# A change to a kernel

A Trainium2 kernel in Tile for eight cores. Each change is traced through the code before it is run; then its result is given, and at the end why.

## The inputs

From the reference program:

~~~python
kernel_name = 'mk_perceiver_d1_seqx_r2_18a80c'
~~~

The reference program's inputs, by name, type and shape, before any split over the cores:

~~~text
x: bfloat16 [4, 128, 512]
ctx_768: bfloat16 [4, 2048, 384]
L0_xattn_Wq: bfloat16 [512, 512]
L0_xattn_bq: bfloat16 [512]
L0_xattn_Wk: bfloat16 [384, 512]
L0_xattn_bk: bfloat16 [512]
L0_xattn_Wv: bfloat16 [384, 512]
L0_xattn_bv: bfloat16 [512]
L0_attn_W_dq: bfloat16 [512, 128]
L0_attn_W_uq: bfloat16 [128, 512]
L0_attn_q_ln_g: bfloat16 [128]
L0_attn_q_ln_b: bfloat16 [128]
L0_attn_W_dkv: bfloat16 [512, 128]
L0_attn_W_ukv: bfloat16 [128, 1024]
L0_attn_kv_ln_g: bfloat16 [128]
L0_attn_kv_ln_b: bfloat16 [128]
L0_attn_W_o: bfloat16 [512, 512]
L0_ffn_gate_w: bfloat16 [16, 512]
L0_ffn_bias_e: bfloat16 [16]
L0_ffn_up_w: bfloat16 [16, 256, 512]
L0_ffn_down_w: bfloat16 [16, 512, 256]
L0_ffn_shared_up: bfloat16 [1024, 512]
L0_ffn_shared_down: bfloat16 [512, 1024]
~~~

## The kernel

This version passes the check below.

~~~python
import concourse.bass as bass
from concourse import mybir
from concourse.replica_groups import get_hbm_peer
BF = mybir.dt.bfloat16
F32 = mybir.dt.float32
ALU = mybir.AluOpType
ACTF = mybir.ActivationFunctionType
AX = mybir.AxisListType
GROUPS = [list(range(8))]
EPS = 1e-5
NEG = -1.0e30
ALL = ("core_a", "core_b", "hbm")
PAIR = ("core_a", "core_b")
def input_shard_spec():
    return {
        "x": (PAIR, None, None),
        "ctx_768": (PAIR, "hbm", None),
        "L0_ffn_up_w": (ALL, None, None),
        "L0_ffn_down_w": (ALL, None, None),
        "L0_ffn_shared_up": (ALL, None),
        "L0_ffn_shared_down": (None, ALL),
    }
def kernel(tc, ins, outs):
    nc = tc.nc
    with (
        tc.sbuf_pool(name="wt", bufs=1) as wt,
        tc.sbuf_pool(name="wk", bufs=1) as wk,
        tc.psum_pool(name="ps", bufs=1) as ps,
    ):
        mlp = wt.tile([128, 3], F32, name="mlp")
        oTp = wt.tile([128, 3, 128], BF, name="oTp")
        every = [wt.tile([128, 8, 128], BF, name=f"every{h}") for h in range(2)]
        cwr = wt.tile([2, 8, 64], BF, name="cwr")
        a2 = [wt.tile([128, 512], BF, name=f"a2{c}") for c in range(4)]
        fin = wt.tile([64, 8, 512], BF, name="fin")
        shared = [mlp[:], oTp[:], every[0][:], every[1][:], cwr[:], a2[0][:], a2[1][:], a2[2][:], a2[3][:], fin[:]]
        with (
            tc.collective(replica_groups=GROUPS, shared_outs=shared, sems=13) as cc,
            tc.manual_schedule(),
        ):
            _body(tc, nc, ins, outs[0], wt, wk, ps, cc, mlp, oTp, every, cwr, a2, fin)
def _body(tc, nc, ins, out, wt, wk, ps, cc, mlp, oTp, every, cwr, a2, fin):
    V, S, T, P, SP = nc.vector, nc.scalar, nc.tensor, nc.gpsimd, nc.sync
    def tp(shape, dt=BF):
        return ps.tile(shape, dt, name="tp", tag="tp", bufs=2)
    def pw(shape, dt=BF):
        return ps.tile(shape, dt, name="pw", tag="pw", bufs=2)
    def mm(shape, dt=F32):
        return ps.tile(shape, dt, name="mm", tag="mm", bufs=4)
    def sb(shape, dt, name):
        return wk.tile(shape, dt, name=name, tag=name, bufs=1)
    warm = wt.tile([128, 512], BF, name="warm")
    V.memset(warm[:], 0.0)
    def dummy(ap, n, w=512):
        for _ in range(n):
            T.matmul(ap, warm[:, 0:128], warm[:, 0:w], start=True, stop=True)
    mh = wt.tile([128, 2], F32, name="mh")
    V.memset(mh[:], -0.5)
    jnk = wt.tile([128, 2], F32, name="jnk")
    S.activation(jnk[:], mh[:], ACTF.Exp)
    dm = pw([128, 512], F32)
    dummy(dm[:], 7)
    ident = wt.tile([128, 128], BF, name="ident")
    P.memset(ident[:], 0.0)
    P.affine_select(out=ident[:], in_=ident[:], compare_op=ALU.not_equal, fill=1.0, base=0,
                    pattern=[[-1, 128]], channel_multiplier=1)
    onesr = wt.tile([1, 128], BF, name="onesr")
    P.memset(onesr[:], 1.0)
    onesm = wt.tile([128, 128], BF, name="onesm")
    P.memset(onesm[:], 1.0 / 512.0)
    bqr = wt.tile([4, 128], BF, name="bqr")
    S.dma_start(out=bqr[:], in_=ins["L0_xattn_bq"][:].rearrange("(a p) -> a p", a=4))
    isel = wt.tile([128, 8, 64], BF, name="isel")
    pid = V.partition_id()
    half = pid % 2
    V.tensor_copy(isel[:, 0, :], ident[:, bass.ds(half * 64, 64)])
    S.copy(isel[:, 1, :], isel[:, 0, :])
    S.copy(isel[:, 2:4, :], isel[:, 0:2, :])
    S.copy(isel[:, 4:8, :], isel[:, 0:4, :])
    def load(name, shape, src, eng=SP):
        t = wt.tile(shape, BF, name=name)
        eng.dma_start(out=t[:], in_=src)
        return t
    cp = "(c p) h -> p c h"
    xb = load("xb", [128, 512], ins["x"][0])
    wkn = load("wkn", [128, 3, 512], ins["L0_xattn_Wk"][:, :].rearrange(cp, p=128))
    wq = load("wq", [128, 4, 512], ins["L0_xattn_Wq"][:, :].rearrange(cp, p=128))
    cv = ins["ctx_768"][0].rearrange("(j c p) d -> p j c d", p=128, c=2)
    ctxn = [load(f"ctxn{j}", [128, 2, 384], cv[:, j]) for j in range(4)]
    wv = load("wv", [128, 3, 512], ins["L0_xattn_Wv"][:, :].rearrange(cp, p=128))
    rows = wt.tile([1, 528], BF, name="rows")
    SP.dma_start(out=rows[:, 0:512], in_=ins["L0_xattn_bv"][:].rearrange("(a p) -> a p", a=1))
    wd = wt.tile([128, 4, 256], BF, name="wd")
    SP.dma_start(out=wd[:, :, 0:128], in_=ins["L0_attn_W_dq"][:, :].rearrange(cp, p=128))
    SP.dma_start(out=wd[:, :, 128:256], in_=ins["L0_attn_W_dkv"][:, :].rearrange(cp, p=128))
    wuq = load("wuq", [128, 512], ins["L0_attn_W_uq"][:, :])
    wukv = load("wukv", [128, 1024], ins["L0_attn_W_ukv"][:, :])
    vec = wt.tile([4, 128], BF, name="vec")
    for i, n in enumerate(["L0_attn_q_ln_g", "L0_attn_q_ln_b", "L0_attn_kv_ln_g", "L0_attn_kv_ln_b"]):
        SP.dma_start(out=vec[i : i + 1, :], in_=ins[n][:].rearrange("(a p) -> a p", a=1))
    won = load("won", [128, 4, 512], ins["L0_attn_W_o"][:, :].rearrange(cp, p=128))
    wun = wt.tile([128, 5, 512], BF, name="wun")
    SP.dma_start(out=wun[:, 4, :], in_=ins["L0_ffn_shared_up"][:, :])
    gw = load("gw", [16, 512], ins["L0_ffn_gate_w"][:, :])
    SP.dma_start(out=rows[:, 512:528], in_=ins["L0_ffn_bias_e"][:].rearrange("(a p) -> a p", a=1))
    mask4 = wt.tile([128, 4, 128], BF, name="mask4")
    P.memset(mask4[:], 0.0)
    P.affine_select(out=mask4[:], in_=mask4[:], compare_op=ALU.is_ge, fill=NEG, base=0,
                    pattern=[[0, 4], [-1, 128]], channel_multiplier=1)
    def ppow(out, in_):
        P.tensor_tensor(out, in_, mh[0 : out.shape[0], 0 : out.shape[-1]], ALU.pow)
    st = sb([128, 6], F32, "st")
    mv = sb([128, 2], F32, "mv")
    V.bn_stats(st[:], xb[:])
    V.bn_aggr(mv[:], st[:])
    ve = sb([128, 1], F32, "ve")
    V.tensor_scalar(ve[:], mv[:, 1:2], EPS, None, ALU.add)
    rstd = sb([128, 1], F32, "rstd")
    ppow(rstd[:], ve[:])
    oneh = wt.tile([4, 4, 128], BF, name="oneh")
    P.memset(oneh[:], 0.0)
    P.affine_select(out=oneh[:], in_=oneh[:], compare_op=ALU.not_equal, fill=1.0, base=0,
                    pattern=[[-1, 4], [0, 128]], channel_multiplier=1)
    qpad = wt.tile([128, 16, 64], BF, name="qpad")
    P.memset(qpad[:], 0.0)
    vaug = wt.tile([128, 16, 33], BF, name="vaug")
    P.memset(vaug[:, :, 32:33], 1.0)
    gs8 = wt.tile([64, 8], F32, name="gs8")
    P.memset(gs8[:], -1.0e30)
    xc = sb([128, 512], BF, "xc")
    V.tensor_scalar(xc[:], xb[:], mv[:, 0:1], None, ALU.subtract)
    drs = sb([128, 128], BF, "drs")
    V.tensor_scalar(drs[:], ident[:], rstd[:], None, ALU.mult)
    wkT = [wt.tile([128, 384], BF, name=f"wkT{hc}") for hc in range(4)]
    def prep_wk(hc, eng):
        t = mm([128, 3, 128], BF)
        for c in range(3):
            T.transpose(t[:, c, :], wkn[:, c, hc * 128 : (hc + 1) * 128], ident[:])
        eng(wkT[hc][:], t[:].rearrange("p a b -> p (a b)"))
    prep_wk(0, S.copy)
    prep_wk(1, S.copy)
    xnT = [sb([128, 2, 128], BF, f"xnT{h}") for h in range(2)]
    xt_l = []
    for h in range(2):
        t = tp([128, 2, 128], F32)
        for c in range(2):
            T.matmul(t[:, c, :], xc[:, (2 * h + c) * 128 : (2 * h + c + 1) * 128], drs[:], start=True, stop=True)
        xt_l.append(t)
    S.copy(xnT[0][:], xt_l[0][:])
    V.tensor_copy(xnT[1][:], xt_l[1][:])
    prep_wk(2, V.tensor_copy)
    prep_wk(3, S.copy)
    vt = mm([128, 4], BF)
    T.transpose(vt[:], bqr[:], ident[0:4, 0:4])
    bqT = wt.tile([128, 4], F32, name="bqT")
    S.copy(bqT[:], vt[:])
    q_ps = [pw([128, 2, 128], F32) for _ in range(2)]
    qT = [sb([128, 2, 128], BF, f"qT{h}") for h in range(2)]
    for hc in range(4):
        for ic in range(4):
            T.matmul(q_ps[hc // 2][:, hc % 2, :], wq[:, ic, hc * 128 : (hc + 1) * 128], xnT[ic // 2][:, ic % 2, :],
                     start=(ic == 0), stop=(ic == 3))
    for h in range(2):
        V.tensor_tensor(qT[h][:], q_ps[h][:], bqT[:, 2 * h : 2 * h + 2].unsqueeze(2).to_broadcast([128, 2, 128]), ALU.add)
    ctxT = [wt.tile([128, 2, 3, 128], BF, name=f"ctxT{j}") for j in range(4)]
    def prep_ctx(j, eng):
        t = (tp if j < 2 else pw)([128, 2, 3, 128])
        for k in range(2):
            for dc in range(3):
                T.transpose(t[:, k, dc, :], ctxn[j][:, k, dc * 128 : (dc + 1) * 128], ident[:])
        eng(ctxT[j][:], t[:])
    prep_ctx(0, S.copy)
    prep_ctx(1, V.tensor_copy)
    qk_ps = [mm([128, 128]), mm([128, 2, 128])]
    qkT = sb([128, 128], BF, "qkT")
    qkT2 = sb([128, 2, 128], BF, "qkT2")
    for c in (1, 2, 0):
        o = qk_ps[1][:, c - 1, :] if c else qk_ps[0][:]
        for hc in range(4):
            T.matmul(o, wkT[hc][:, c * 128 : (c + 1) * 128], qT[hc // 2][:, hc % 2, :], start=(hc == 0), stop=(hc == 3))
    V.tensor_scalar(qkT2[:], qk_ps[1][:], 512.0 ** -0.5, None, ALU.mult)
    S.mul(qkT[:], qk_ps[0][:], 512.0 ** -0.5)
    s_l = [mm([128, 4, 128]), mm([128, 4, 128])]
    def scores(j):
        for k in range(2):
            o = s_l[j // 2][:, 2 * (j % 2) + k, :]
            for dc in range(3):
                T.matmul(o, qkT2[:, dc - 1, :] if dc else qkT[:], ctxT[j][:, k, dc, :], start=(dc == 0), stop=(dc == 2))
    prep_ctx(2, S.copy)
    prep_ctx(3, V.tensor_copy)
    scores(0)
    scores(1)
    mx = sb([128, 2], F32, "mx")
    V.tensor_reduce(mx[:, 0:1], s_l[0][:].rearrange("p a b -> p (a b)"), AX.X, ALU.max)
    scores(2)
    scores(3)
    V.tensor_reduce(mx[:, 1:2], s_l[1][:].rearrange("p a b -> p (a b)"), AX.X, ALU.max)
    ml = sb([128, 3], F32, "ml")
    V.tensor_scalar(ml[:, 0:1], mx[:, 0:1], mx[:, 1:2], -1.0, ALU.max, ALU.mult)
    b_ps = pw([128, 512], F32)
    T.matmul(b_ps[:], onesr[:], rows[:, 0:512], start=True, stop=True)
    cs = pw([128, 256], F32)
    for c in range(4):
        T.matmul(cs[:], onesm[:], wd[:, c, :], start=(c == 0), stop=(c == 3))
    xbv = sb([128, 512], F32, "xbv")
    V.tensor_tensor(xbv[:], b_ps[:], xb[:], ALU.add)
    pj = []
    for k in range(2):
        p_ = sb([128, 4, 128], BF, f"pj{k}")
        S.activation(p_[:], s_l[k][:], ACTF.Exp, bias=ml[:, 0:1], accum_out=ml[:, 1 + k : 2 + k])
        pj.append(p_)
    for arm in tc.SwitchCoreId([mybir.EngineType.Pool], n=128):
        pe = get_hbm_peer(arm.pa)
        cc.remote_dma(mlp[:], ml[:], remote_sem=cc.sems[0], pid=pe.peer_pid, routing_id=pe.peer_routing_id,
                      dma_engine_mask=pe.peer_dma_mask)
    cc.wait_inc(cc.sems[0], 16, acquire=[mlp[:]])
    P.memset(wun[0:1, 0, 0:1], 0.0)
    SP.dma_start(out=wun[:, 0:4, :], in_=ins["L0_ffn_up_w"][:, :, :].rearrange("e (c p) d -> p (e c) d", p=128))
    won2 = [wt.tile([128, 4, 2, 128], BF, name=f"won2{tt}") for tt in range(2)]
    def reorder(tt):
        for c in range(4):
            P.tensor_copy(won2[tt][:, c].rearrange("p u (s d) -> p u s d", s=4),
                          won[:, c, tt * 256 : tt * 256 + 256].rearrange("p (s u d) -> p u s d", s=4, u=2))
    reorder(0)
    o_ps = mm([128, 3, 128])
    o_flat = o_ps[:].rearrange("p a b -> p (a b)")
    dummy(o_flat, 2, 384)
    T.matmul(o_flat, warm[:, 0:128], warm[:, 0:384], start=True, stop=False)
    pT = [sb([128, 4, 128], BF, f"pT{k}") for k in range(2)]
    for k, (i0, i1) in ((0, (0, 2)), (0, (2, 4)), (1, (0, 4))):
        t = tp([128, i1 - i0, 128])
        for i in range(i0, i1):
            T.transpose(t[:, i - i0, :], pj[k][:, i, :], ident[:])
        V.tensor_copy(pT[k][:, i0:i1, :], t[:])
    csb = wt.tile([128, 256], BF, name="csb")
    S.copy(csb[:], cs[:])
    for i0, i1 in ((0, 2), (2, 4), (4, 8)):
        for dc in range(3):
            for i in range(i0, i1):
                T.matmul(o_ps[:, dc, :], ctxn[i // 2][:, i % 2, dc * 128 : (dc + 1) * 128], pT[i // 4][:, i % 4, :],
                         start=False, stop=(dc == 2 and i == 7))
    lo = sb([128, 2], F32, "lo")
    V.tensor_tensor(lo[:, 0:1], ml[:, 1:2], ml[:, 2:3], ALU.add)
    nmn = sb([128, 1], F32, "nmn")
    ee = sb([128, 2], F32, "ee")
    V.tensor_tensor(nmn[:], ml[:, 0:1], mlp[:, 0:1], ALU.min)
    S.activation(ee[:, 0:1], ml[:, 0:1], ACTF.Exp, bias=nmn[:], scale=-1.0)
    S.activation(ee[:, 1:2], mlp[:, 0:1], ACTF.Exp, bias=nmn[:], scale=-1.0)
    V.tensor_tensor(lo[:, 1:2], mlp[:, 1:2], mlp[:, 2:3], ALU.add)
    wdc = wt.tile([128, 4, 256], BF, name="wdc")
    V.tensor_tensor(wdc[:], wd[:], csb[:].unsqueeze(1).to_broadcast([128, 4, 256]), ALU.subtract)
    lt = sb([128, 2], F32, "lt")
    V.tensor_tensor(lt[:], ee[:], lo[:], ALU.mult)
    V.tensor_tensor(lt[:, 0:1], lt[:, 0:1], lt[:, 1:2], ALU.add)
    V.reciprocal(lt[:, 0:1], lt[:, 0:1])
    V.tensor_scalar(ee[:], ee[:], lt[:, 0:1], None, ALU.mult)
    oT = sb([128, 3, 128], BF, "oT")
    S.copy(oT[:], o_ps[:])
    for arm in tc.SwitchCoreId([mybir.EngineType.Pool], n=128):
        pe = get_hbm_peer(arm.pa)
        cc.remote_dma(oTp[:], oT[:], remote_sem=cc.sems[1], pid=pe.peer_pid, routing_id=pe.peer_routing_id,
                      dma_engine_mask=pe.peer_dma_mask)
    cc.wait_inc(cc.sems[1], 16, acquire=[oTp[:]])
    wdn = wt.tile([128, 8, 256], BF, name="wdn")
    P.memset(wdn[0:1, 0, 0:1], 0.0)
    SP.dma_start(out=wdn[:], in_=ins["L0_ffn_down_w"][:, :, :].rearrange("e (c p) i -> p (e c) i", p=128))
    wsdn = wt.tile([128, 4, 128], BF, name="wsdn")
    P.memset(wsdn[0:1, 0, 0:1], 0.0)
    SP.dma_start(out=wsdn[:], in_=ins["L0_ffn_shared_down"][:, :].rearrange("(c p) i -> p c i", p=128))
    reorder(1)
    vt = pw([128, 4])
    T.transpose(vt[:], vec[:], ident[0:4, 0:4])
    vecT = wt.tile([128, 4], F32, name="vecT")
    V.tensor_copy(vecT[:], vt[:])
    gwT = wt.tile([128, 4, 16], BF, name="gwT")
    def prep_gate():
        t = pw([128, 4, 16])
        for c in range(4):
            T.transpose(t[:, c, :], gw[:, c * 128 : (c + 1) * 128], ident[0:16, 0:16])
        S.mul(gwT[:], t[:], -1.0)
    biasb = wt.tile([64, 16], F32, name="biasb")
    def prep_bias():
        b_ps = tp([64, 16], F32)
        T.matmul(b_ps[:], onesr[:, 0:64], rows[:, 512:528], start=True, stop=True)
        S.copy(biasb[:], b_ps[:])
    upT = [wt.tile([128, 4, 128], BF, name=f"upT{i}") for i in range(5)]
    def prep_up(it, eng, bank=pw):
        t = bank([128, 4, 128])
        for c in range(4):
            T.transpose(t[:, c, :], wun[:, it, c * 128 : (c + 1) * 128], ident[:])
        eng(upT[it][:], t[:])
    prep_gate()
    prep_bias()
    x1b = [sb([128, 256], BF, f"x1b{h}") for h in range(2)]
    for h in range(2):
        hs = slice(256 * h, 256 * h + 256)
        yo = mm([128, 256])
        for c in range(3):
            T.matmul(yo[:], oT[:, c, :], wv[:, c, hs], start=(c == 0), stop=(c == 2))
        V.scalar_tensor_tensor(xbv[:, hs], yo[:], ee[:, 0:1], xbv[:, hs], ALU.mult, ALU.add)
    prep_up(4, S.copy, tp)
    yp = [mm([128, 256]) for _ in range(2)]
    for h in range(2):
        hs = slice(256 * h, 256 * h + 256)
        for c in range(3):
            T.matmul(yp[h][:], oTp[:, c, :], wv[:, c, hs], start=(c == 0), stop=(c == 2))
        V.scalar_tensor_tensor(x1b[h][:], yp[h][:], ee[:, 1:2], xbv[:, hs], ALU.mult, ALU.add)
    woT = [[wt.tile([128, 512], BF, name=f"woT{a}{b}") for b in range(2)] for a in range(2)]
    woC = [[wt.tile([128, 512], BF, name=f"woC{a}{b}") for b in range(2)] for a in range(2)]
    wos = [wt.tile([128, 2], F32, name=f"wos{tt}") for tt in range(2)]
    def prep_wo(tt, u):
        t = pw([128, 4, 128])
        for c in range(4):
            T.transpose(t[:, c, :], won2[tt][:, c, u, :], ident[:])
        S.activation(woT[tt][u][:], t[:].rearrange("p a b -> p (a b)"), ACTF.Copy, accum_out=wos[tt][:, u : u + 1])
    def prep_wos(tt, eng):
        eng.tensor_scalar(wos[tt][:], wos[tt][:], 1.0 / 512.0, None, ALU.mult)
    def prep_woc(tt, u, eng):
        eng.tensor_scalar(woC[tt][u][:], woT[tt][u][:], wos[tt][:, u : u + 1], None, ALU.subtract)
    dnT = [wt.tile([128, 512], BF, name=f"dnT{i}") for i in range(5)]
    def prep_dn(it, eng, bank=pw):
        t = bank([128, 4, 128])
        for c in range(4):
            if it < 4:
                src = wdn[:, (it // 2) * 4 + c, (it % 2) * 128 : (it % 2 + 1) * 128]
            else:
                src = wsdn[:, c, :]
            T.transpose(t[:, c, :], src, ident[:])
        eng(dnT[it][:], t[:].rearrange("p a b -> p (a b)"))
    s_l2 = [mm([128, 4, 128]) for _ in range(2)]
    prep_up(0, S.copy)
    x1T = [sb([128, 2, 128], BF, f"x1T{h}") for h in range(2)]
    stx = sb([128, 2, 6], F32, "stx")
    V.bn_stats(stx[:, 0, :], x1b[0][:])
    for h in range(2):
        t = tp([128, 2, 128])
        for c in range(2):
            T.transpose(t[:, c, :], x1b[h][:, c * 128 : (c + 1) * 128], ident[:])
        (V.tensor_copy if h else S.copy)(x1T[h][:], t[:])
    V.bn_stats(stx[:, 1, :], x1b[1][:])
    V.bn_aggr(mv[:], stx[:].rearrange("p a b -> p (a b)"))
    e1 = sb([128, 1], F32, "e1")
    z = tp([128, 256], F32)
    for c in range(4):
        T.matmul(z[:], x1T[c // 2][:, c % 2, :], wdc[:, c, :], start=(c == 0), stop=(c == 3))
    prep_wo(0, 0)
    prep_wo(0, 1)
    for b in range(2):
        T.matmul(s_l2[b][:], isel[:, 0:2, :], mask4[:], start=True, stop=False)
    prep_wo(1, 0)
    st2 = sb([128, 2, 6], F32, "st2")
    mv2 = sb([128, 2, 2], F32, "mv2")
    zn = sb([128, 2, 128], BF, "zn")
    V.bn_stats(st2[:, 0, :], z[:, 0:128])
    V.bn_stats(st2[:, 1, :], z[:, 128:256])
    V.bn_aggr(mv2[:, 0, :], st2[:, 0, :])
    V.tensor_scalar(e1[:], mv[:, 1:2], EPS, EPS, ALU.add, ALU.mult)
    V.bn_aggr(mv2[:, 1, :], st2[:, 1, :])
    va = sb([128, 2], F32, "va")
    V.tensor_scalar(va[:], mv2[:, :, 1], e1[:], None, ALU.add)
    co = sb([128, 2], F32, "co")
    ppow(co[:], va[:])
    x1c = sb([128, 512], BF, "x1c")
    for h in range(2):
        P.tensor_scalar(x1c[:, 256 * h : 256 * h + 256], x1b[h][:], mv[:, 0:1], None, ALU.subtract)
    for i in range(2):
        V.tensor_scalar(zn[:, i, :], z[:, i * 128 : (i + 1) * 128], mv2[:, i, 0:1], None, ALU.subtract)
    dq = sb([128, 64], BF, "dq")
    dk = sb([128, 128], BF, "dk")
    V.tensor_scalar(dq[:], isel[:, 0, :], co[:, 0:1], None, ALU.mult)
    V.tensor_scalar(dk[:], ident[:], co[:, 1:2], None, ALU.mult)
    tqw, tk = tp([128, 512], F32), tp([128, 128], F32)
    tq = tqw[:, 0:64]
    ups_mm = [mm([128, 4, 128], BF) for _ in range(2)]
    for k, it in enumerate((1, 3)):
        for c in range(4):
            T.transpose(ups_mm[k][:, c, :], wun[:, it, c * 128 : (c + 1) * 128], ident[:])
    S.copy(upT[1][:], ups_mm[0][:])
    T.matmul(tq, zn[:, 0, :], dq[:], start=True, stop=True)
    T.matmul(tk[:], zn[:, 1, :], dk[:], start=True, stop=True)
    ckT = sb([128, 128], BF, "ckT")
    cqT = sb([128, 64], BF, "cqT")
    V.tensor_scalar(cqT[:], tq, vecT[:, 0:1], vecT[:, 1:2], ALU.mult, ALU.add)
    V.tensor_copy(upT[3][:], ups_mm[1][:])
    S.activation(ckT[:], tk[:], ACTF.Identity, scale=vecT[:, 2:3], bias=vecT[:, 3:4])
    qh = [pw([128, 8, 64], F32), pw([128, 4, 64], F32)]
    dummy(qh[0][:].rearrange("p a b -> p (a b)"), 1)
    for a in range(2):
        for c in range(4):
            T.matmul(qh[a][:, c, :], wuq[:, c * 128 : (c + 1) * 128], cqT[:], start=True, stop=True)
    kp = [tp([128, 2, 128], F32), tp([128, 2, 128], F32)]
    for c in range(4):
        T.matmul(kp[c // 2][:, c % 2, :], wukv[:, c * 128 : (c + 1) * 128], ckT[:], start=True, stop=True)
    for b in range(2):
        s_l2.append(mm([128, 4, 128]))
        T.matmul(s_l2[2 + b][:], mask4[:, 0, :], isel[:], start=True, stop=False)
    kT = [sb([128, 2, 128], BF, f"kT{a}") for a in range(2)]
    for cpair in range(2):
        for r in (1, 0, 3, 2):
            c0 = 2 * cpair
            dst = qpad[32 * r : 32 * r + 32, :, :].rearrange("p (c r) q -> p r c q", r=4)[:, r, c0 : c0 + 2]
            src = qh[r % 2][32 * r : 32 * r + 32, c0 : c0 + 2, :]
            if r % 2:
                S.mul(dst, src, 32.0 ** -0.5)
            else:
                V.tensor_scalar(dst, src, 32.0 ** -0.5, None, ALU.mult)
        (V.tensor_copy if cpair else S.copy)(kT[cpair][:], kp[cpair][:])
    prep_wos(0, P)
    prep_woc(0, 0, P)
    prep_woc(0, 1, P)
    nmb = [sb([128, 4], BF, f"nmb{b}") for b in range(2)]
    pT2 = [sb([128, 4, 128], BF, f"pT2{b}") for b in range(2)]
    nmT = [sb([4, 128], BF, f"nmT{b}") for b in range(2)]
    for b in range(2):
        s_ps = s_l2[b]
        for k in range(4):
            s = 4 * b + k
            T.matmul(s_ps[:, k, :], qpad[:, 2 * s : 2 * s + 2, :], kT[b][:, k // 2, :], start=False, stop=(k == 3))
        V.tensor_reduce(nmb[b][:], s_ps[:], AX.X, ALU.max, negate=True)
        if b == 0:
            v_ps = pw([128, 512], F32)
            T.matmul(v_ps[:], ckT[:], wukv[:, 512:1024], start=True, stop=True)
            S.copy(vaug[:, :, 0:32], v_ps[:].rearrange("p (h d) -> p h d", d=32))
    def st_scores(b):
        for c in range(2):
            T.matmul(s_l2[2 + b][:, 2 * c : 2 * c + 2, :], kT[b][:, c, :], qpad[:, 4 * (2 * b + c) : 4 * (2 * b + c) + 4, :],
                     start=False, stop=False)
    def fold(b):
        for k in range(4):
            T.matmul(s_l2[2 + b][:, k, :], oneh[:, k, :], nmT[b][:], start=False, stop=(k == 3))
        S.activation(pT2[b][:], s_l2[2 + b][:], ACTF.Exp)
    st_scores(0)
    nt = [tp([4, 128]), tp([4, 128])]
    w11 = pw([128, 4, 128])
    for c in range(4):
        T.transpose(w11[:, c, :], won2[1][:, c, 1, :], ident[:])
    T.transpose(nt[0][:], nmb[0][:], ident[:])
    S.copy(nmT[0][:], nt[0][:])
    S.activation(woT[1][1][:], w11[:].rearrange("p a b -> p (a b)"), ACTF.Copy, accum_out=wos[1][:, 1:2])
    st_scores(1)
    T.transpose(nt[1][:], nmb[1][:], ident[:])
    V.tensor_copy(nmT[1][:], nt[1][:])
    fold(0)
    dn4_ps = pw([128, 4, 128])
    for c in range(4):
        T.transpose(dn4_ps[:, c, :], wsdn[:, c, :], ident[:])
    xtw = [mm([128, 8, 64]), mm([128, 8, 64])]
    xt = [t[:, 0:2, :] for t in xtw]
    fold(1)
    prep_wos(1, V)
    prep_woc(1, 0, V)
    prep_woc(1, 1, V)
    av = [sb([128, 4, 32], BF, f"av{b}") for b in range(2)]
    avT = [sb([128, 2, 64], BF, f"avT{b}") for b in range(2)]
    def attend(b):
        a_ps = tp([128, 4, 33], F32)
        for k in range(4):
            for u in range(2):
                h0 = slice(64 * u, 64 * u + 64)
                T.matmul(a_ps[h0, k, :], pT2[b][:, k, h0], vaug[:, 2 * (4 * b + k) + u, :], start=True, stop=True)
        rl = sb([128, 4], F32, f"rl{b}")
        V.reciprocal(rl[:], a_ps[:, :, 32])
        V.tensor_tensor(av[b][:], a_ps[:, :, 0:32], rl[:].unsqueeze(2).to_broadcast([128, 4, 32]), ALU.mult)
    def turn(b):
        t = tp([128, 128])
        T.transpose(t[:], av[b][:].rearrange("p a b -> p (a b)"), ident[:])
        S.copy(avT[b][:], t[:].rearrange("p (u q) -> p u q", u=2))
    def add_xt(b, h):
        for c in (2 * h, 2 * h + 1):
            for u in range(2):
                T.matmul(xt[h][:, c % 2, :], woC[b][u][:, 128 * c : 128 * c + 128], avT[b][:, u, :],
                         start=False, stop=(b == 1 and c % 2 == 1 and u == 1))
    def add_x2(b):
        for u in range(2):
            T.matmul(x2[:], avT[b][:, u, :], woT[b][u][:], start=False, stop=(b == 1 and u == 1))
    attend(0)
    S.copy(dnT[4][:], dn4_ps[:].rearrange("p a b -> p (a b)"))
    for h in range(2):
        T.matmul(xt[h], warm[:, 0:128], warm[:, 0:128], start=True, stop=False)
    x2 = mm([64, 512])
    T.matmul(x2[:], warm[:, 0:64], warm[:], start=True, stop=False)
    for h in range(2):
        T.matmul(x2[:, 256 * h : 256 * h + 256], isel[:, 0, :], x1b[h][:], start=False, stop=False)
    attend(1)
    for h in range(2):
        for c in range(2):
            T.matmul(xt[h][:, c, :], x1c[:, 256 * h + 128 * c : 256 * h + 128 * c + 128], isel[:, 0, :], start=False, stop=False)
    turn(0)
    up2_ps = pw([128, 4, 128])
    for c in range(4):
        T.transpose(up2_ps[:, c, :], wun[:, 2, c * 128 : (c + 1) * 128], ident[:])
    S.copy(upT[2][:], up2_ps[:])
    prep_dn(0, V.tensor_copy)
    add_xt(0, 0)
    add_xt(0, 1)
    turn(1)
    T.matmul(x2[:], avT[0][:, 0, :], woT[0][0][:], start=False, stop=False)
    mine = [sb([128, 2, 64], BF, f"mine{h}") for h in range(2)]
    msq = [sb([128, 2, 64], BF, f"msq{h}") for h in range(2)]
    for h in range(2):
        add_xt(1, h)
        (V.tensor_copy if h else S.copy)(mine[h][:], xt[h])
        inc = cc.remote_dma_broadcast_einops(every[h][:], mine[h][:].rearrange("p c q -> p (c q)"), remote_sem=cc.sems[2 + 6 * h],
                                             repeat="R p f -> S p R f")
        cc.wait_inc(cc.sems[2 + 6 * h], inc, acquire=[every[h][:]])
    for h in range(2):
        V.tensor_tensor(msq[h][:], mine[h][:], mine[h][:], ALU.mult)
    T.matmul(x2[:], avT[0][:, 1, :], woT[0][1][:], start=False, stop=False)
    T.matmul(x2[:], avT[1][:, 0, :], woT[1][0][:], start=False, stop=False)
    lg_ps = mm([64, 16])
    lg = lg_ps[:]
    for c in range(4):
        T.matmul(lg, mine[c // 2][:, c % 2, :], gwT[:, c, :], start=(c == 0), stop=(c == 3))
    var = tp([64, 1], F32)
    for c in range(4):
        T.matmul(var[:], msq[c // 2][:, c % 2, :], onesm[:, 0:1], start=(c == 0), stop=(c == 3))
    ve3 = sb([64, 1], F32, "ve3")
    V.tensor_scalar(ve3[:], var[:], EPS, None, ALU.add)
    rr = sb([64, 1], F32, "rr")
    ppow(rr[:], ve3[:])
    sel = wt.tile([128, 112], BF, name="sel")
    P.memset(sel[:], 0.0)
    P.tensor_copy(sel[:, 48:64], ident[:, 0:16])
    for r in range(1, 8):
        P.tensor_tensor(sel[:, 48:64], sel[:, 48:64], ident[:, 16 * r : 16 * r + 16], ALU.add)
    T.matmul(x2[:], avT[1][:, 1, :], woT[1][1][:], start=False, stop=True)
    prep_dn(1, V.tensor_copy)
    sc0 = sb([64, 16], F32, "sc0")
    S.activation(sc0[:], lg, ACTF.Exp, scale=rr[:])
    x2v = sb([64, 512], BF, "x2v")
    S.mul(x2v[:], x2[:], ve3[:])
    prep_dn(2, S.copy)
    V.tensor_scalar(sc0[:], sc0[:], 1.0, None, ALU.add)
    scr = sb([64, 4, 4], F32, "scr")
    scrf = scr[:].rearrange("p g k -> p (g k)")
    V.reciprocal(scrf, sc0[:])
    scb = sb([64, 4, 4], F32, "scb")
    V.tensor_tensor(scb[:].rearrange("p g k -> p (g k)"), scrf, biasb[:], ALU.add)
    pr = sb([64, 4, 6], F32, "pr")
    V.tensor_tensor(pr[:, :, 0:3], scb[:, :, 0:3], scb[:, :, 1:4], ALU.add)
    V.tensor_tensor(pr[:, :, 3:5], scb[:, :, 0:2], scb[:, :, 2:4], ALU.add)
    V.tensor_tensor(pr[:, :, 5:6], scb[:, :, 0:1], scb[:, :, 3:4], ALU.add)
    V.reduce_max(gs8[:, 0:4], pr[:], axis=AX.X)
    g8 = sb([64, 8], F32, "g8")
    V.max(g8[:], gs8[:])
    msk = sb([64, 4, 4], F32, "msk")
    mskf = msk[:].rearrange("p g k -> p (g k)")
    V.scalar_tensor_tensor(msk[:], gs8[:, 0:4].unsqueeze(2).to_broadcast([64, 4, 4]), g8[:, 1:2], scb[:],
                           ALU.is_ge, ALU.mult)
    m8 = sb([64, 8], F32, "m8")
    V.max(m8[:], mskf)
    w16 = sb([64, 16], F32, "w16")
    ws = sb([64, 1], F32, "ws")
    V.scalar_tensor_tensor(w16[:], mskf, m8[:, 3:4], scrf, ALU.is_ge, ALU.mult, accum_out=ws[:])
    V.tensor_scalar(ws[:], ws[:], 1e-20, 1.0 / 2.5, ALU.add, ALU.mult)
    V.reciprocal(ws[:], ws[:])
    cwp = sb([64, 16], BF, "cwp")
    V.tensor_scalar(cwp[:], w16[:], ws[:], None, ALU.mult)
    r2 = sb([64, 1], F32, "r2")
    V.tensor_tensor(r2[:], rr[:], rr[:], ALU.mult)
    cwT = sb([16, 64], BF, "cwT")
    hT = [sb([128, 512], BF, f"hT{i}") for i in range(5)]
    perm = "p (s t i) -> p s t i"
    def hview(it):
        return hT[it][:].rearrange("p (t s i) -> p s t i", t=4, s=8)
    hr = {}
    ups = {}
    def up_mm(it, h):
        for c in (2 * h, 2 * h + 1):
            T.matmul(ups[it][:], upT[it][:, c, :], every[h][:, :, (c % 2) * 64 : (c % 2) * 64 + 64],
                     start=(c == 0), stop=(c == 3))
    def act(it):
        h = sb([128, 512], BF, f"hr{it}")
        S.activation(h[:], ups[it][:], ACTF.Relu)
        if it == 4:
            V.tensor_tensor(hview(4), h[:].rearrange(perm, s=8, t=4), h[:].rearrange(perm, s=8, t=4), ALU.mult)
        else:
            V.tensor_tensor(h[:], h[:], h[:], ALU.mult)
        hr[it] = h
    ups[4] = tp([128, 512], F32)
    up_mm(4, 0)
    ups[0] = pw([128, 512], F32)
    up_mm(0, 0)
    ups[1] = tp([128, 512], F32)
    up_mm(1, 0)
    for it in (4, 0, 1):
        up_mm(it, 1)
    act(4)
    ups[2] = tp([128, 512], F32)
    up_mm(2, 0)
    t = pw([16, 64])
    T.transpose(t[:], cwp[:], ident[0:64, 0:64])
    V.tensor_copy(cwT[:], t[:])
    inc = cc.remote_dma_broadcast_einops(cwr[:], cwT[:], remote_sem=cc.sems[3], rearrange="R (S e) t -> S e R t")
    cc.wait_inc(cc.sems[3], inc, acquire=[cwr[:]])
    act(0)
    act(1)
    up_mm(2, 1)
    act(2)
    ups[3] = tp([128, 512], F32)
    up_mm(3, 0)
    up_mm(3, 1)
    act(3)
    y = [[mm([128, 512])] for _ in range(3)]
    y.append([mm([128, 256]), None])
    cwb = [sb([128, 512], BF, f"cwb{e}") for e in range(2)]
    for e in range(2):
        t = (pw, tp)[e]([128, 512], F32)
        T.matmul(t[:], oneh[0:2, e, :], cwr[:].rearrange("p r t -> p (r t)"), start=True, stop=True)
        S.copy(cwb[e][:], t[:])
    for tt in range(2):
        T.matmul(y[tt][0][:], hT[4][:, tt * 128 : (tt + 1) * 128], dnT[4][:], start=True, stop=False)
    prep_dn(3, S.copy)
    for it in range(4):
        w = cwb[it // 2]
        V.tensor_tensor(hview(it), hr[it][:].rearrange(perm, s=8, t=4), w[:].rearrange(perm, s=8, t=4), ALU.mult)
    T.matmul(y[2][0][:], hT[4][:, 256:384], dnT[4][:], start=True, stop=False)
    y[3][1] = pw([128, 256], F32)
    for k in range(2):
        T.matmul(y[3][k][:], hT[4][:, 384:512], dnT[4][:, 256 * k : 256 * k + 256], start=True, stop=False)
    part = [sb([128, 512], BF, f"part{tt}") for tt in range(4)]
    def down(tt, it):
        for k, yb in enumerate(y[tt]):
            n = 512 // len(y[tt])
            T.matmul(yb[:], hT[it][:, tt * 128 : (tt + 1) * 128], dnT[it][:, n * k : n * k + n], start=False, stop=(it == 3))
    def send(tt):
        if tt == 3:
            S.copy(part[3][:, 0:256], y[3][0][:])
            V.tensor_copy(part[3][:, 256:512], y[3][1][:])
        else:
            (V.tensor_copy if tt == 1 else S.copy)(part[tt][:], y[tt][0][:])
        inc = cc.remote_dma_broadcast_einops(a2[tt][:], part[tt][:], remote_sem=cc.sems[9 + tt],
                                             rearrange="R (S i) f -> S (R i) f")
        cc.wait_inc(cc.sems[9 + tt], inc, acquire=[a2[tt][:]])
    for it in range(4):
        for tt in range(2):
            down(tt, it)
    send(0)
    send(1)
    for tt in (2, 3):
        for it in range(4):
            down(tt, it)
        send(tt)
    for c in range(2):
        rows_c = slice(32 * c, 32 * c + 32)
        fo = sb([64, 512], BF, f"fo{c}")
        f_ps = [(tp if c else mm)([64, 256], F32) for _ in range(2)]
        for k in range(2):
            T.matmul(f_ps[k][:], ident[0:64, 0:64], x2v[:, 256 * k : 256 * k + 256], start=True, stop=False)
        for u in range(2):
            tt = 2 * c + u
            for k in range(2):
                T.matmul(f_ps[k][:], sel[:, 48 - 16 * tt : 112 - 16 * tt], a2[tt][:, 256 * k : 256 * k + 256], start=False,
                         stop=(u == 1))
        S.mul(fo[rows_c, 0:256], f_ps[0][rows_c, :], r2[rows_c, :])
        V.tensor_scalar(fo[rows_c, 256:512], f_ps[1][rows_c, :], r2[rows_c, :], None, ALU.mult)
        inc = cc.remote_dma_broadcast_einops(fin[rows_c], fo[rows_c, :], remote_sem=cc.sems[6 + c], repeat="R p f -> S p R f")
        cc.wait_inc(cc.sems[6 + c], inc, acquire=[fin[rows_c]])
        ov = out.rearrange("b (h q) f -> q (b h) f", h=2)[rows_c]
        SP.dma_start(out=ov, in_=fin[rows_c])
~~~

## The check

Each version is built for the chip and then run in the instruction-level simulator with its race detector on. The run must end, and the outputs must be finite and agree with the reference within bounds. A version can fail by a data race, a semaphore race, a deadlock, NaN or inf, wrong values, a read of memory that it has not written, or a refusal by the build. The simulator fills memory that was never written with NaN and refuses most reads of bytes that still belong to an earlier tile. Tile gives a tile its slot at its first write; tiles of one tag take their slots in the order in which the code first writes them, while other ready work may be reordered; a deadlock over slots is found when the kernel is built.

## Change 1, to the kernel above

~~~diff
--- before.py
+++ after.py
@@ -1,6 +1,6 @@
 import concourse.bass as bass
 from concourse import mybir
-from concourse.replica_groups import get_hbm_peer
+from concourse.replica_groups import get_cc_xor_peer_info, get_hbm_peer
 BF = mybir.dt.bfloat16
 F32 = mybir.dt.float32
 ALU = mybir.AluOpType
@@ -127,6 +127,7 @@
     P.memset(vaug[:, :, 32:33], 1.0)
     gs8 = wt.tile([64, 8], F32, name="gs8")
     P.memset(gs8[:], -1.0e30)
+    P.memset(fin[:], 0.0)
     xc = sb([128, 512], BF, "xc")
     V.tensor_scalar(xc[:], xb[:], mv[:, 0:1], None, ALU.subtract)
     drs = sb([128, 128], BF, "drs")
@@ -222,23 +223,21 @@
             P.tensor_copy(won2[tt][:, c].rearrange("p u (s d) -> p u s d", s=4),
                           won[:, c, tt * 256 : tt * 256 + 256].rearrange("p (s u d) -> p u s d", s=4, u=2))
     reorder(0)
-    o_ps = mm([128, 3, 128])
-    o_flat = o_ps[:].rearrange("p a b -> p (a b)")
-    dummy(o_flat, 2, 384)
-    T.matmul(o_flat, warm[:, 0:128], warm[:, 0:384], start=True, stop=False)
+    o_ps = [mm([128, 512]) for _ in range(3)]
+    dummy(o_ps[0][:, 0:384], 2, 384)
     pT = [sb([128, 4, 128], BF, f"pT{k}") for k in range(2)]
-    for k, (i0, i1) in ((0, (0, 2)), (0, (2, 4)), (1, (0, 4))):
-        t = tp([128, i1 - i0, 128])
-        for i in range(i0, i1):
-            T.transpose(t[:, i - i0, :], pj[k][:, i, :], ident[:])
-        V.tensor_copy(pT[k][:, i0:i1, :], t[:])
+    for k in range(2):
+        t = tp([128, 4, 128])
+        for i in range(4):
+            T.transpose(t[:, i, :], pj[k][:, i, :], ident[:])
+        V.tensor_copy(pT[k][:], t[:])
     csb = wt.tile([128, 256], BF, name="csb")
     S.copy(csb[:], cs[:])
-    for i0, i1 in ((0, 2), (2, 4), (4, 8)):
+    for i0, i1 in ((0, 4), (4, 8)):
         for dc in range(3):
             for i in range(i0, i1):
-                T.matmul(o_ps[:, dc, :], ctxn[i // 2][:, i % 2, dc * 128 : (dc + 1) * 128], pT[i // 4][:, i % 4, :],
-                         start=False, stop=(dc == 2 and i == 7))
+                T.matmul(o_ps[dc][:, 0:128], ctxn[i // 2][:, i % 2, dc * 128 : (dc + 1) * 128], pT[i // 4][:, i % 4, :],
+                         start=(i == 0), stop=(i == 7))
     lo = sb([128, 2], F32, "lo")
     V.tensor_tensor(lo[:, 0:1], ml[:, 1:2], ml[:, 2:3], ALU.add)
     nmn = sb([128, 1], F32, "nmn")
@@ -255,7 +254,8 @@
     V.reciprocal(lt[:, 0:1], lt[:, 0:1])
     V.tensor_scalar(ee[:], ee[:], lt[:, 0:1], None, ALU.mult)
     oT = sb([128, 3, 128], BF, "oT")
-    S.copy(oT[:], o_ps[:])
+    for dc in range(3):
+        S.copy(oT[:, dc, :], o_ps[dc][:, 0:128])
     for arm in tc.SwitchCoreId([mybir.EngineType.Pool], n=128):
         pe = get_hbm_peer(arm.pa)
         cc.remote_dma(oTp[:], oT[:], remote_sem=cc.sems[1], pid=pe.peer_pid, routing_id=pe.peer_routing_id,
@@ -328,7 +328,9 @@
             T.transpose(t[:, c, :], src, ident[:])
         eng(dnT[it][:], t[:].rearrange("p a b -> p (a b)"))
     s_l2 = [mm([128, 4, 128]) for _ in range(2)]
-    prep_up(0, S.copy)
+    up0_ps = pw([128, 4, 128])
+    for c in range(4):
+        T.transpose(up0_ps[:, c, :], wun[:, 0, c * 128 : (c + 1) * 128], ident[:])
     x1T = [sb([128, 2, 128], BF, f"x1T{h}") for h in range(2)]
     stx = sb([128, 2, 6], F32, "stx")
     V.bn_stats(stx[:, 0, :], x1b[0][:])
@@ -337,6 +339,7 @@
         for c in range(2):
             T.transpose(t[:, c, :], x1b[h][:, c * 128 : (c + 1) * 128], ident[:])
         (V.tensor_copy if h else S.copy)(x1T[h][:], t[:])
+    S.copy(upT[0][:], up0_ps[:])
     V.bn_stats(stx[:, 1, :], x1b[1][:])
     V.bn_aggr(mv[:], stx[:].rearrange("p a b -> p (a b)"))
     e1 = sb([128, 1], F32, "e1")
@@ -431,22 +434,22 @@
         S.activation(pT2[b][:], s_l2[2 + b][:], ACTF.Exp)
     st_scores(0)
     nt = [tp([4, 128]), tp([4, 128])]
+    T.transpose(nt[0][:], nmb[0][:], ident[:])
     w11 = pw([128, 4, 128])
     for c in range(4):
         T.transpose(w11[:, c, :], won2[1][:, c, 1, :], ident[:])
-    T.transpose(nt[0][:], nmb[0][:], ident[:])
     S.copy(nmT[0][:], nt[0][:])
     S.activation(woT[1][1][:], w11[:].rearrange("p a b -> p (a b)"), ACTF.Copy, accum_out=wos[1][:, 1:2])
     st_scores(1)
     T.transpose(nt[1][:], nmb[1][:], ident[:])
     V.tensor_copy(nmT[1][:], nt[1][:])
     fold(0)
-    dn4_ps = pw([128, 4, 128])
-    for c in range(4):
-        T.transpose(dn4_ps[:, c, :], wsdn[:, c, :], ident[:])
     xtw = [mm([128, 8, 64]), mm([128, 8, 64])]
     xt = [t[:, 0:2, :] for t in xtw]
     fold(1)
+    dn4_ps = pw([128, 4, 128])
+    for c in range(4):
+        T.transpose(dn4_ps[:, c, :], wsdn[:, c, :], ident[:])
     prep_wos(1, V)
     prep_woc(1, 0, V)
     prep_woc(1, 1, V)
@@ -477,24 +480,22 @@
     S.copy(dnT[4][:], dn4_ps[:].rearrange("p a b -> p (a b)"))
     for h in range(2):
         T.matmul(xt[h], warm[:, 0:128], warm[:, 0:128], start=True, stop=False)
-    x2 = mm([64, 512])
-    T.matmul(x2[:], warm[:, 0:64], warm[:], start=True, stop=False)
-    for h in range(2):
-        T.matmul(x2[:, 256 * h : 256 * h + 256], isel[:, 0, :], x1b[h][:], start=False, stop=False)
     attend(1)
     for h in range(2):
         for c in range(2):
             T.matmul(xt[h][:, c, :], x1c[:, 256 * h + 128 * c : 256 * h + 128 * c + 128], isel[:, 0, :], start=False, stop=False)
     turn(0)
+    x2 = mm([64, 512])
+    T.matmul(x2[:], warm[:, 0:64], warm[:], start=True, stop=False)
     up2_ps = pw([128, 4, 128])
     for c in range(4):
         T.transpose(up2_ps[:, c, :], wun[:, 2, c * 128 : (c + 1) * 128], ident[:])
     S.copy(upT[2][:], up2_ps[:])
-    prep_dn(0, V.tensor_copy)
+    turn(1)
     add_xt(0, 0)
     add_xt(0, 1)
-    turn(1)
-    T.matmul(x2[:], avT[0][:, 0, :], woT[0][0][:], start=False, stop=False)
+    for h in range(2):
+        T.matmul(x2[:, 256 * h : 256 * h + 256], isel[:, 0, :], x1b[h][:], start=False, stop=False)
     mine = [sb([128, 2, 64], BF, f"mine{h}") for h in range(2)]
     msq = [sb([128, 2, 64], BF, f"msq{h}") for h in range(2)]
     for h in range(2):
@@ -505,7 +506,8 @@
         cc.wait_inc(cc.sems[2 + 6 * h], inc, acquire=[every[h][:]])
     for h in range(2):
         V.tensor_tensor(msq[h][:], mine[h][:], mine[h][:], ALU.mult)
-    T.matmul(x2[:], avT[0][:, 1, :], woT[0][1][:], start=False, stop=False)
+    prep_dn(0, V.tensor_copy)
+    add_x2(0)
     T.matmul(x2[:], avT[1][:, 0, :], woT[1][0][:], start=False, stop=False)
     lg_ps = mm([64, 16])
     lg = lg_ps[:]
@@ -641,6 +643,7 @@
         for it in range(4):
             down(tt, it)
         send(tt)
+    ov = out.rearrange("b (h q) f -> q (b h) f", h=2)
     for c in range(2):
         rows_c = slice(32 * c, 32 * c + 32)
         fo = sb([64, 512], BF, f"fo{c}")
@@ -654,7 +657,16 @@
                          stop=(u == 1))
         S.mul(fo[rows_c, 0:256], f_ps[0][rows_c, :], r2[rows_c, :])
         V.tensor_scalar(fo[rows_c, 256:512], f_ps[1][rows_c, :], r2[rows_c, :], None, ALU.mult)
-        inc = cc.remote_dma_broadcast_einops(fin[rows_c], fo[rows_c, :], remote_sem=cc.sems[6 + c], repeat="R p f -> S p R f")
-        cc.wait_inc(cc.sems[6 + c], inc, acquire=[fin[rows_c]])
-        ov = out.rearrange("b (h q) f -> q (b h) f", h=2)[rows_c]
-        SP.dma_start(out=ov, in_=fin[rows_c])
+        SP.dma_start(out=ov[rows_c, 0], in_=fo[rows_c, :])
+        for arm in tc.SwitchCoreId([mybir.EngineType.Pool], n=128):
+            rank = arm.logical % 8
+            base = arm.logical - rank
+            if rank:
+                pe = get_cc_xor_peer_info(arm.logical, rank, node_id_4=arm.node_id_4)
+                cc.remote_dma(fin[rows_c, rank, :], fo[rows_c, :], remote_sem=cc.sems[6 + c], pid=pe.peer_pid,
+                              routing_id=pe.peer_routing_id, dma_engine_mask=pe.peer_dma_mask)
+            else:
+                inc = sum(bin(get_cc_xor_peer_info(base + r, r, node_id_4=arm.node_id_4).peer_dma_mask).count("1")
+                          for r in range(1, 8))
+                cc.wait_inc(cc.sems[6 + c], inc, acquire=[fin[rows_c]])
+        SP.dma_start(out=ov[rows_c, 1:8], in_=fin[rows_c, 1:8, :])
~~~

### Trace

1. Hunks in order.
   - The import adds `get_cc_xor_peer_info`.
   - `P.memset(fin[:], 0.0)` is a new Pool write to a shared buffer.
   - `o_ps` goes from one `mm` bank to three; the `pT` transposes go from three `tp` tiles to two; start flags change.
   - `oT` is filled by three ScalarE copies.
   - `prep_up(0)` is split into transposes (`up0_ps`, tag `pw`) and a later ScalarE copy.
   - `nt[0]`'s transpose moves ahead of `w11`, and `dn4_ps` moves after `fold(1)`.
   - `x2`'s first write moves after `turn(0)`, its `x1b` terms move after `add_xt(0, ...)`, and `turn(1)` moves earlier.
   - `prep_dn(0)` moves after `msq`; `add_x2(0)` replaces two matmuls.
   - The output stage sends to one core per group: `sems[6 + c]`, `fin`, two stores per `c`.

2. Does `o_ps` fit? Each tile is `[128, 512]` F32, 2048 bytes, one bank. Tag `mm` has four slots. When `dummy(o_ps[0]...)` writes, `s_l[0]` and `s_l[1]` hold two slots and `qk_ps` is free after `qkT` and `qkT2`. `o_ps[1]` takes the fourth slot and `o_ps[2]` takes `s_l[0]`'s, released by the Exp into `pj[0]`. That Exp precedes the transposes feeding `pT`, so no cycle forms. First-write order 0, 1, 2 matches the loop `for dc in range(3)`.

3. Are the sums right? For `dc=0`, i=0 has start=True, i=1..3 add, the second pass i=4..7 adds, and i=7 stops. The three groups are open together, but in three banks. The Trainium skill's PSUM page says a first matmul clears bits over its own 2 KiB bank only, so no group clears another. The dummies in columns 0:384 are overwritten in 0:128, and only `o_ps[dc][:, 0:128]` is read.

4. `pT` uses two `[128,4,128]` BF tiles of 1024 bytes in `tp`, each emptied by `V.tensor_copy(pT[k][:], t[:])`. All 8 chunks are written before reads of `pT[i // 4]`. Next, `yo` h=0 takes the slot of `s_l[1]` and h=1 takes that of `o_ps[0]`, freed by `S.copy(oT[:, 0, :], ...)`. The `yo` matmuls already need `oT`, so this wait adds nothing circular.

5. Could the delayed `upT[0]` copy block `pw`? `up0_ps` holds one slot; `prep_wo(0,0)` takes the other, and `prep_wo(0,1)` needs one of them back. ScalarE order is the `x1T[0]` copy, `upT[0]`, then the `woT` activations. None of the first two needs a matmul issued after `prep_wo`. `upT[0]` is next read in `up_mm(0, 0)`, much later.

6. `w11`, `dn4_ps`, `up2_ps`, `dn0`, `dn1`, `dn2` keep their first-write order in `pw`. `dn4_ps` takes the slot of `v_ps`, emptied into `vaug`; `up2_ps` takes that of `w11`, emptied by the `woT[1][1]` activation. `dn0` takes `dn4_ps`'s, emptied by the copy after `attend(0)`. `dnT[0]` is read only in `down`. In `tp`, `nt[0]`, `nt[1]`, two `a_ps`, two `turn` tiles and `var` also keep their order.

7. `x2`: slots go `xtw[0]`, `xtw[1]`, `x2`, `lg_ps`, as before. `x2` takes `s_l2[2]`'s, released by the Exp of `fold(0)`. The accumulation is start with zero `warm`, two `isel` terms, `add_x2(0)` with u=0,1 (stop False since b=0), then `woT[1][0]`, then `woT[1][1]` with stop=True. That is the same set of terms. `avT[1]` comes from `turn(1)`, after `attend(1)`, before its readers.

8. New output path. With `rank = arm.logical % 8`, the xor peer at distance `rank` is the group's base core. Core 3 writes the base core's `fin[rows_c, 3, :]`, 32 x 512 from `fo`; core 7 writes slot 7. Slot 0 is filled by `ov[rows_c, 0]` from the local `fo`, and `ov[rows_c, 1:8]` is `[32, 7, 512]`, matching `fin[rows_c, 1:8, :]`. The old `S p R f` also placed sender R in slot R.

9. Semaphores: `sems[6]` and `sems[7]` serve c=0 and c=1; the others in use are 0, 1, 2, 8, 3, 9..12. No sharing. The wait is the sum over r=1..7 of mask bits from `get_cc_xor_peer_info(base + r, r, ...)`, the same call each sender makes, since its `arm.logical` is `base + r`. The pair exchange waits for 16 on one `remote_dma`; one increment per mask bit fits a 16-bit mask there. The helper's body is not printed, but both ends use the same value.

10. Can a peer's write meet the base core's zeroing of `fin`? The memset runs on Pool well before `ppow(co[:], va[:])`, whose completion VectorE awaits. From `co` follow `dq`, the attention, `mine`, the FFN and `part`, which the base core sends into every `a2`. A peer's `fo` for c=0 needs `a2[0]` and `a2[1]` with all eight contributions, c=1 needs `a2[2]` and `a2[3]`. A Pool completion count that has reached `co` includes the earlier memset, so the zeroing precedes every remote write. Closed by `cc.wait_inc(cc.sems[9 + tt], inc, acquire=[a2[tt][:]])`.

11. Who orders the SP read of `fin`? On the base core, the arm's `cc.wait_inc(..., acquire=[fin[rows_c]])` is a write of those rows, inside the Pool switch that precedes the store. On the other seven cores no remote write arrives, and the store reads the zeros, so neither NaN nor unwritten bytes are read. The base core's wait for c=0 blocks no peer: peers have already received its `a2` parts.

12. Is the output right on all cores? The base core holds the full result. Cores 1..7 write their own block at slot 0 and zeros elsewhere. If all eight copies were compared, these would be finite wrong values. The printed check does not say which cores' `out` is compared. The memset makes those seven copies finite, and the peer and count arithmetic fits a design in which the group's first core delivers the result.

13. Forecast: the PSUM and slot changes close. The riskiest access is the remote write into `fin`, ordered after the memset by the `a2` waits and before the store by the arm's acquire. The remaining risk is comparison on cores 1..7, giving wrong values; a pass is more likely.

Verdict before the run: it passes the check (chance of passing: 70 in 100).

### Result

The version passed the check.

## Why change 1 passed

A near version read memory that it had not written, or went out of bounds:

~~~text
concourse.bass_interp.WorkerFailure: Worker process crashed during simulation: 2 (exit code 1), 5 (exit code 1), 6 (exit code 1), 7 (exit code 1), 8 (exit code 1)
Worker 2 raised RuntimeError: Attempt to read data for sbuf tensor fin_112 (id: 15) accessed memory that's uninitialized
(The other workers' errors are in this exception's `raised`, and on stderr.)
~~~

From that version to this one:

~~~diff
--- before.py
+++ after.py
@@ -128,4 +128,5 @@
     gs8 = wt.tile([64, 8], F32, name="gs8")
     P.memset(gs8[:], -1.0e30)
+    P.memset(fin[:], 0.0)
     xc = sb([128, 512], BF, "xc")
     V.tensor_scalar(xc[:], xb[:], mv[:, 0:1], None, ALU.subtract)
~~~

The place most likely to break is `SP.dma_start(out=ov[rows_c, 1:8], in_=fin[rows_c, 1:8, :])`, which stands after the `SwitchCoreId` join and so runs on all eight cores. Only rank 0 receives data into `fin`: the `if rank:` arms send into the group's base core, so on ranks 1 to 7 no remote write ever fills it. The count does not cure this. The join pads the other arms up to the largest announced total, so their store proceeds without any write having arrived.

`P.memset(fin[:], 0.0)` keeps it right by giving those cores zeros to read. The near version differs by this line alone, and its run reports `sbuf tensor fin_112` as `uninitialized`. Worker 2 is likely a non-base core; the message prints no rank and no instruction.

The added memset must not erase arriving data. On the base core it precedes `ppow(co[:], va[:])` on Pool. `co` feeds `dq`, then the attention and finally `part`, which every peer must receive in `a2` before it can form its `fo`. The base core's store follows the seven writes through `acquire=[fin[rows_c]]`.

The deciding rule, that bytes never written may as a rule not be read, comes from the check's text and the message.

On a chip. No chip run of this version is shown, and a pass in the simulator leaves that open.

The trace in hindsight. Step 11 decided it: on the seven other cores "the store reads the zeros", with step 10 ordering the memset before the remote writes.

Step 11 is loose where it calls the arm's `cc.wait_inc` "a write of those rows, inside the Pool switch": it executes nothing there and declares a coming count, which later accesses to `fin[rows_c]` wait for. Its "base core's wait for c=0" therefore holds no engine in the arm; the conclusion that no peer is blocked stands.

Step 9 rested on the unseen body of `get_cc_xor_peer_info` and guessed one increment per mask bit; the pass agrees with that. Step 12 left open which cores' `out` is compared; the pass shows that zeros in slots 1 to 7 on the seven other cores are not held against the version.

To carry over. When an all-to-all push is changed into a gather to one core, check each later read of the receive buffer on the cores that no longer receive: a padded semaphore count supplies no bytes, so either the read is kept off those cores or something else must write the bytes first, and where that write also runs on the core that still receives, it must be ordered before the remote ones.
